# A change to a kernel

A Trainium2 kernel in raw Bass. Each change is traced through the code before it is run; then its result is given, and at the end why.

## The inputs

From the reference program:

~~~python
kernel_name = 'mk_conv_seq_d2_conv_nchw16_r2_356d16'
_drawn_inputs = setup_inputs
def setup_inputs(seed: int=0):
    np.random.seed(seed)
    _w = jnp.asarray
    def _rec_inputs():
        import jax
        import jax.numpy as jnp
        _gk = jax.random.key(seed)
        x = -7.109e-05 + 0.9999 * jax.random.normal(jax.random.fold_in(_gk, 1), (1, 16, 1024, 1024), jnp.float32)
        return x
    x = _rec_inputs()
    def _L0_conv_setup():
        import jax, jax.numpy as jnp
        import numpy as np
        EPS = 1e-06
        key = jax.random.key(seed)
        k0, k1, k2 = jax.random.split(key, 3)
        B, H, S, MW = (1, 16, 1024, 32)
        x = jax.random.normal(k0, (B, H, S, S), dtype=jnp.float32)
        W1 = jax.random.normal(k1, (1, MW), dtype=jnp.float32)
        b1 = jnp.zeros((MW,), dtype=jnp.float32)
        W2 = jax.random.normal(k2, (MW, H), dtype=jnp.float32) * (1.0 / np.sqrt(MW))
        b2 = jnp.zeros((H,), dtype=jnp.float32)
        c = jnp.float32(0.1)
        L_multiplier = jnp.float32(1.0)
        init_L = jnp.float32(512.0)
        return {'x': x, 'W1': W1, 'b1': b1, 'W2': W2, 'b2': b2, 'c': c, 'L_multiplier': L_multiplier, 'init_L': init_L}
    _L0_conv_all = _L0_conv_setup()
    _L0_conv_in = {k: v for k, v in _L0_conv_all.items() if k in ('W1', 'b1', 'W2', 'b2', 'c', 'L_multiplier', 'init_L')}
    del _L0_conv_all
    def _L1_conv_setup():
        import jax, jax.numpy as jnp
        import numpy as np
        B, N, T, S = (1, 16, 1024, 1024)
        G, I = (1, 2)
        M = N // G
        key = jax.random.key(seed)
        ks = jax.random.split(key, 8)
        return {'inputs': jax.random.normal(ks[0], (B, N, T, S), dtype=jnp.float32), 'qw1': jax.random.normal(ks[1], (B, T, G, I, M), dtype=jnp.float32) * 0.05, 'qw2': jax.random.normal(ks[2], (B, T, G, I, M), dtype=jnp.float32) * 0.05, 'kw1': jax.random.normal(ks[3], (B, S, G, I, M), dtype=jnp.float32) * 0.05, 'kw2': jax.random.normal(ks[4], (B, S, G, I, M), dtype=jnp.float32) * 0.05, 'qdd': jax.random.normal(ks[5], (B, T, G, M), dtype=jnp.float32) * 0.05, 'kdd': jax.random.normal(ks[6], (B, S, G, M), dtype=jnp.float32) * 0.05, 'w': jax.random.normal(ks[7], (G, M, M), dtype=jnp.float32) * 0.02}
    _L1_conv_all = _L1_conv_setup()
    _L1_conv_in = {k: v for k, v in _L1_conv_all.items() if k in ('qw1', 'qw2', 'kw1', 'kw2', 'qdd', 'kdd', 'w')}
    del _L1_conv_all
    return {'x': x, 'L0_conv_W1': _L0_conv_in['W1'], 'L0_conv_b1': _L0_conv_in['b1'], 'L0_conv_W2': _L0_conv_in['W2'], 'L0_conv_b2': _L0_conv_in['b2'], 'L0_conv_c': _L0_conv_in['c'], 'L0_conv_L_multiplier': _L0_conv_in['L_multiplier'], 'L0_conv_init_L': _L0_conv_in['init_L'], 'L1_conv_qw1': _L1_conv_in['qw1'], 'L1_conv_qw2': _L1_conv_in['qw2'], 'L1_conv_kw1': _L1_conv_in['kw1'], 'L1_conv_kw2': _L1_conv_in['kw2'], 'L1_conv_qdd': _L1_conv_in['qdd'], 'L1_conv_kdd': _L1_conv_in['kdd'], 'L1_conv_w': _L1_conv_in['w']}
def setup_inputs(seed=0):
    import zlib
    import numpy as np
    out = dict(_drawn_inputs(seed))
    spreads = {'L0_conv_b1': (0.0, 0.1), 'L0_conv_b2': (0.0, 0.1)}
    factors = {'L1_conv_qw1': 4.033, 'L1_conv_qw2': 4.011, 'L1_conv_kw1': 3.98, 'L1_conv_kw2': 3.996}
    for name, (base, spread) in spreads.items():
        noise = np.random.default_rng([zlib.crc32(name.encode()), seed]).standard_normal(out[name].shape)
        drawn = base * np.exp(spread * noise) if base else spread * noise
        out[name] = jnp.asarray(drawn.astype(out[name].dtype))
    for name, factor in factors.items():
        out[name] = (out[name] * factor).astype(out[name].dtype)
    return out
~~~

## The kernel

This version passes the check below. Lines that stand in the diff are not repeated here, as marked.

~~~python
import concourse.bass as bass
from concourse import mybir
F32 = mybir.dt.float32
ALU = mybir.AluOpType
ACT = mybir.ActivationFunctionType
P = 128
H = 16
S = 1024
W = 128
BLOCKS = S // W
REGIONS = S // W
HALF = REGIONS // 2
GS = 2
GROUPS = BLOCKS // GS
GP = H * GS
HID = 32
SLOTS = P // HID
ROWS = 8
TILES = W // ROWS
COLS = ROWS * W
BANK = 512
# ... lines 22 to 37 stand in the diff
    a_mats = nc.dram_tensor("a_mats", (REGIONS, CHUNKS, H, H, CHUNK), F32, kind="Internal").ap()
    b_mats = nc.dram_tensor("b_mats", (BLOCKS, H, H, W), F32, kind="Internal").ap()
    from contextlib import ExitStack
    with ExitStack() as ctx:
        def sb(name, shape):
            return ctx.enter_context(nc.sbuf_tensor(name, shape, F32))
        def sem(name):
            return ctx.enter_context(nc.semaphore(name))
        y = sb("y", [P, W // 2, W, 2])
        x_stage = sb("x_stage", [P, XSLOTS, XROWS, W])
        mixed = sb("mixed", [P, W, W])
        mats_b = sb("mats_b", [P, GS * H * W])
        mats_a = [sb(f"mats_a{i}", [P, GS * H * CHUNK]) for i in range(2)]
        hidden = sb("hidden", [P, RING, COLS])
        log_table = sb("log_table", [P, TABLE])
        row_scale = sb("row_scale", [P, S])
        w2_blocks = sb("w2_blocks", [P, 2, P])
        w2_rows = sb("w2_rows", [P, H])
        ident = sb("ident", [P, P])
        a_inputs = sb("a_inputs", [P, 896])
        w1_col = sb("w1_col", [P, 1])
        b1_col = sb("b1_col", [P, 1])
        b2_col = sb("b2_col", [P, 2])
        relu_b1 = sb("relu_b1", [P, 1])
        zero_col = sb("zero_col", [P, 1])
        slot_col = sb("slot_col", [P, 1])
        c_col = sb("c_col", [P, 1])
        thr_col = sb("thr_col", [P, 3])
        spare_b = mixed[:].rearrange("p t s -> p (t s)")
        spare_a = hidden[:].rearrange("p r c -> p (r c)")
        comp = {"a": spare_a[:, 0:2048], "b": spare_b[:, 0:2048]}
        term = {"a": spare_a[:, 2048:4096], "b": spare_b[:, 2048:4096]}
        turned = {"a": spare_a[:, 2048:4096], "b": spare_b[:, 4096:6144]}
        first = {"a": a_inputs[:, 0:256], "b": spare_b[:, 6144:6400]}
        second = {"a": a_inputs[:, 256:512], "b": spare_b[:, 6400:6656]}
        diag = {"a": a_inputs[:, 512:640], "b": spare_b[:, 6656:6784]}
        w_eye = a_inputs[:, 640:896]
        main = ctx.enter_context(nc.psum_tensor("main", [P, 2, COLS], F32))
        bias = ctx.enter_context(nc.psum_tensor("bias", [P, 2, COLS], F32))
        weights_in = {"a": sem("weights_in_a"), "b": sem("weights_in_b")}
        consts_in = sem("consts_in")
        w2_in = sem("w2_in")
        w1_in = sem("w1_in")
        b2_in = sem("b2_in")
        zeroed = sem("zeroed")
        mats_zeroed = sem("mats_zeroed")
        indices_made = sem("indices_made")
        ident_made = sem("ident_made")
        dve_step = sem("dve_step")
        w2_placed = sem("w2_placed")
        logs_wanted = sem("logs_wanted")
        logs_made = sem("logs_made")
        tables_made = sem("tables_made")
        comp_made = sem("comp_made")
        a_transposed = sem("a_transposed")
        a_turned = sem("a_turned")
        mats_out = {"a": sem("mats_out_a"), "b": sem("mats_out_b")}
        relu_b1_made = sem("relu_b1_made")
        table_loaded = sem("table_loaded")
        const_bias_made = sem("const_bias_made")
        const_bias_read = sem("const_bias_read")
        x_in = [sem(f"x_in{i}") for i in range(XSLOTS)]
        a_in = [sem(f"a_in{i}") for i in range(2)]
        b_in = sem("b_in")
        nd_ready = sem("nd_ready")
        hidden_ready = sem("hidden_ready")
        hidden_used = sem("hidden_used")
        y_ready = sem("y_ready")
        y_const_ready = sem("y_const_ready")
        main_ready = sem("main_ready")
        main_taken = sem("main_taken")
# ... lines 109 to 155 stand in the diff
        @block.sync
        def _(sp):
            def load_compact(part, v1, v2, vd):
                for dst, src in ((first[part], v1), (second[part], v2)):
                    sp.dma_start(dst.rearrange("p (b i) -> p b i", b=BLOCKS),
                                 src.rearrange("o (b p) g i m -> p (o b) (g i m)", p=P)).then_inc(weights_in[part], DMA)
                sp.dma_start(diag[part].rearrange("p (b m) -> p b m", b=BLOCKS),
                             vd.rearrange("o (b p) g m -> p (o b) (g m)", p=P)).then_inc(weights_in[part], DMA)
# ... lines 164 to 170 stand in the diff
                t0 = k * W + i * XROWS
                for b in range(BLOCKS):
                    sp.dma_start(of_block(x_stage, XSLOTS * XROWS * W, b, slot * XROWS * W, [[1, XROWS * W]]),
                                 x[0, :, t0:t0 + XROWS, b * W:(b + 1) * W]).then_inc(x_in[slot], DMA)
            def load_mats_a(q):
                if q >= 2:
                    sp.wait_ge(main_ready, a_tiles_through(q - 2))
                for b in range(BLOCKS):
                    sp.dma_start(of_block(mats_a[q % 2], GS * H * CHUNK, b, b % GS * CHUNK, [[GS * CHUNK, H], [1, CHUNK]]),
                                 a_mats[q // CHUNKS, q % CHUNKS]).then_inc(a_in[q % 2], DMA)
            def load_mats_b():
                for b in range(BLOCKS):
                    sp.dma_start(of_block(mats_b, GS * H * W, b, b % GS * W, [[GS * W, H], [1, W]]),
                                 b_mats[b]).then_inc(b_in, DMA)
            def save_mats(part):
                for half in range(2):
                    sp.wait_ge(main_taken if part == "b" else a_turned, half + 1)
                    src = turned[part][:, half * COLS:(half + 1) * COLS]
                    m = slice(half * (H // 2), (half + 1) * (H // 2))
                    if part == "b":
                        dst = b_mats[:, m].rearrange("b m n j -> (m n) b j")
                        src = src.rearrange("p (b j) -> p b j", b=BLOCKS)
                    else:
                        dst = a_mats[:, :, m].rearrange("k c m n e -> (m n) (k c) e")
                        src = src.rearrange("p (kc e) -> p kc e", e=CHUNK)
                    sp.dma_start(dst, src).then_inc(mats_out[part], DMA)
            sp.dma_start(c_col[:], c.partition_broadcast(P)).then_inc(consts_in, DMA)
            sp.dma_start(thr_col[:, 0:1], L_mult.partition_broadcast(P)).then_inc(consts_in, DMA)
            sp.dma_start(thr_col[:, 1:2], init_L.partition_broadcast(P)).then_inc(consts_in, DMA)
            for col, vector in ((w1_col, W1), (b1_col, b1)):
                sp.dma_start(col[:, 0:1], bass.AP(vector.tensor, vector.offset, [[0, SLOTS], [1, HID], [1, 1]]))\
                    .then_inc(w1_in, DMA)
            sp.dma_start(w2_rows[:], bass.AP(W2.tensor, W2.offset, [[0, SLOTS], [H, HID], [1, H]])).then_inc(w2_in, DMA)
            for g in range(GROUPS):
                sp.dma_start(b2_col[GP * g:GP * (g + 1), 0:1],
                             bass.AP(b2.tensor, b2.offset, [[1, H], [0, GS], [1, 1]])).then_inc(b2_in, DMA)
            load_compact("b", kw1, kw2, kdd)
            load_x(0)
            load_x(1)
            load_compact("a", qw1, qw2, qdd)
            sp.dma_start(w_eye, w.rearrange("g m n -> g (m n)").partition_broadcast(P)).then_inc(weights_in["a"], DMA)
            for q in range(2, XSLOTS):
                load_x(q)
            save_mats("b")
            sp.wait_ge(mats_out["b"], 2 * DMA)
            sp.wait_ge(mats_zeroed, 3)
            load_mats_b()
            for q in range(XSLOTS, XCHUNKS + XSLOTS):
                load_x(q)
            save_mats("a")
            sp.wait_ge(mats_out["a"], 2 * DMA)
# ... lines 222 to 242 stand in the diff
                           allow_small_or_imprecise_dtypes=True).then_inc(indices_made, 1)
            pool.wait_ge(indices_made, 1)
            for q in range(SLOTS):
                nc.gpsimd.iota(slot_col[HID * q:HID * (q + 1), :], pattern=[[1, 1]], base=W * q,
                               channel_multiplier=0, allow_small_or_imprecise_dtypes=True).then_inc(indices_made, 1)
            pool.wait_ge(indices_made, SLOTS + 1)
            nc.gpsimd.memset(ident[:], 0.0).then_inc(ident_made, 1)
            pool.wait_ge(ident_made, 1)
            nc.gpsimd.affine_select(out=ident[:], in_=ident[:], compare_op=ALU.not_equal, fill=1.0, base=0,
                                    pattern=[[-1, P]], channel_multiplier=1).then_inc(ident_made, 1)
            pool.wait_ge(ident_made, 2)
            for i in range(2):
                nc.gpsimd.memset(mats_a[i][:], 0.0).then_inc(mats_zeroed, 1)
            pool.wait_ge(tables_made, 1)
            pool.wait_ge(logs_made, 2)
            for k in range(REGIONS):
# ... lines 259 to 272 stand in the diff
                            hidden_tile(h).rearrange("p (j s) -> p j s", j=ROWS),
                            bass.AP(logs.tensor, logs.offset, [list(logs.ap[0]), [1, ROWS], [1, W]]),
                            bass.AP(scales.tensor, scales.offset, [list(scales.ap[0]), [1, ROWS], [0, W]]),
                            ALU.mult).then_inc(nd_ready, 1)
        @block.scalar
        def _(act):
            act.wait_ge(zeroed, 1)
            nc.scalar.activation(relu_b1[:], zero_col[:], ACT.Ln, bias=1.0).then_inc(table_loaded, 1)
            act.wait_ge(logs_wanted, 1)
            nc.scalar.activation(row_scale[:, 0:W], row_scale[:, 0:W], ACT.Ln, bias=1.0, scale=c_col[:, 0:1])\
                .then_inc(logs_made, 1)
            act.wait_ge(logs_wanted, 2)
            nc.scalar.activation(log_table[:], log_table[:], ACT.Ln, bias=1.0, scale=c_col[:, 0:1]).then_inc(logs_made, 1)
            nc.scalar.activation(row_scale[:, W:], row_scale[:, W:], ACT.Ln, bias=1.0, scale=c_col[:, 0:1])\
                .then_inc(logs_made, 1)
            act.wait_ge(w1_in, 2 * DMA)
            act.wait_ge(table_loaded, 1)
# ... lines 290 to 317 stand in the diff
                    if k == 0:
# ... lines 319 to 346 stand in the diff
            def step(instruction):
                steps[0] += 1
                instruction.then_inc(dve_step, 1)
                dve.wait_ge(dve_step, steps[0])
            def absolute(ap):
                return dve.scalar_tensor_tensor(out=ap, in0=ap, scalar=-1.0, in1=ap, op0=ALU.mult, op1=ALU.max)
            dve.memset(zero_col[:], 0.0).then_inc(zeroed, 1)
            dve.memset(w2_blocks[:], 0.0).then_inc(zeroed, 1)
            dve.wait_ge(consts_in, 3 * DMA)
            step(absolute(c_col[:]))
            step(dve.tensor_tensor(thr_col[:, 2:3], thr_col[:, 0:1], thr_col[:, 1:2], ALU.mult))
            step(absolute(thr_col[:, 2:3]))
            dve.wait_ge(indices_made, SLOTS + 1)
            dve.tensor_scalar(row_scale[:, 0:W], log_table[:, W - 1:2 * W - 1], thr_col[:, 2:3], None, ALU.max)\
               .then_inc(logs_wanted, 1)
            step(dve.tensor_scalar(row_scale[:, W:], log_table[:, 2 * W - 1:], thr_col[:, 2:3], None, ALU.max))
            dve.tensor_scalar(log_table[:], log_table[:], slot_col[:, 0:1], 0.0, ALU.subtract, ALU.max)\
               .then_inc(logs_wanted, 1)
            dve.wait_ge(w2_in, DMA)
            dve.wait_ge(zeroed, 2)
            for q in range(SLOTS):
                at = q // GS * GP + q % GS
                rows_q = w2_rows[HID * q:HID * (q + 1), :]
                dve.tensor_copy(bass.AP(w2_blocks, HID * q * 2 * P + at, [[2 * P, HID], [P + P // 2, 2], [GS, H]]),
                                rows_q.unsqueeze(1).to_broadcast([HID, 2, H])).then_inc(w2_placed, 1)
            def square(ap):
                return ap.rearrange("p (b m n) -> p b m n", b=BLOCKS, m=H)
            def rank_one(part, i, dst):
                shape = [P, BLOCKS, H, H]
                u = first[part].rearrange("p (b i m) -> p b i m", b=BLOCKS, i=2)[:, :, i, :]
                v = second[part].rearrange("p (b i m) -> p b i m", b=BLOCKS, i=2)[:, :, i, :]
                return dve.tensor_tensor(square(dst), u.unsqueeze(3).to_broadcast(shape),
                                         v.unsqueeze(2).to_broadcast(shape), ALU.mult)
            def diagonal(ap, blocks):
                return bass.AP(ap.tensor, ap.offset, [list(ap.ap[0]), [H * H, blocks], [H + 1, H]])
            def compact(part):
                dve.wait_ge(weights_in[part], DMA * (3 + (part == "a")))
                if part == "a":
                    eye = diagonal(w_eye, 1)
                    step(dve.tensor_scalar(eye, eye, 1.0, None, ALU.add))
                rank_one(part, 0, comp[part])
                step(rank_one(part, 1, term[part]))
                step(dve.tensor_tensor(comp[part], comp[part], term[part], ALU.add))
                if part == "a":
                    whole = comp[part].rearrange("p (b f) -> p b f", b=BLOCKS)
                    step(dve.tensor_tensor(whole, whole, w_eye.unsqueeze(1).to_broadcast([P, BLOCKS, H * H]), ALU.add))
                on = diagonal(comp[part], BLOCKS)
                dve.tensor_tensor(on, on, diag[part].rearrange("p (b m) -> p b m", b=BLOCKS), ALU.add)\
                   .then_inc(comp_made, 1)
            def invert(part):
                step(dve.tensor_scalar(row_scale[:, part], row_scale[:, part], EPS, None, ALU.add))
                step(dve.reciprocal(row_scale[:, part], row_scale[:, part]))
                dve.tensor_scalar(row_scale[:, part], row_scale[:, part], w1_col[:, 0:1], None, ALU.mult)\
                   .then_inc(tables_made, 1)
            dve.wait_ge(logs_made, 1)
            dve.wait_ge(w1_in, 2 * DMA)
            invert(slice(0, W))
            dve.wait_ge(b2_in, GROUPS * DMA)
            step(dve.tensor_copy(b2_col[:, 1:2], b2_col[:, 0:1]))
            dve.wait_ge(const_bias_made, 1)
            dve.tensor_tensor(b2_col[P // 2:, 1:2], b2_col[P // 2:, 0:1], bias[P // 2:, 1, 0:1], ALU.add)\
               .then_inc(const_bias_read, 1)
            dve.wait_ge(const_bias_read, 1)
            compact("b")
            def finish_tile(k, T):
# ... lines 412 to 449 stand in the diff
            compact("a")
            for half in range(2):
# ... lines 452 to 462 stand in the diff
                pe.wait_ge(comp_made, 1 + (part == "a"))
                for half in range(2):
                    for b in range(BLOCKS):
                        at = (2 * b + half) * P
                        mm = pe.transpose(psum[:, half, b * P:(b + 1) * P], comp[part][:, at:at + P], ident[:])
                    mm.then_inc(ready, 1)
            pe.wait_ge(ident_made, 2)
            pe.wait_ge(w2_placed, SLOTS)
            pe.wait_ge(relu_b1_made, 1)
            for g in range(2):
                mm = pe.matmul(bias[:, 1, 0:1], w2_blocks[:, g, :], relu_b1[:, 0:1], start=(g == 0), stop=(g == 1))
            mm.then_inc(const_bias_made, 1)
            pe.wait_ge(const_bias_read, 1)
            def of_group(g):
# ... lines 477 to 524 stand in the diff
                    pe.wait_ge(y_const_ready, (k + 1) * XCHUNKS)
                if k == 0:
                    pe.wait_ge(b_in, PER_LOAD)
                for C in range(TILES):
# ... lines 529 to 539 stand in the diff
def kernel(**inputs):
    import numpy as np
    import concourse.bacc as bacc
    from concourse.bass_utils import run_bass_kernel_spmd
    nc = bacc.Bacc("TRN2", target_bir_lowering=False, num_devices=1, dynamic_dma_scratch_size=SMALL_SCRATCH)
    arrays, args = {}, []
    for name in _INS:
        a = np.ascontiguousarray(inputs[name])
        if a.ndim < 2 and a.size == 1:
            a = a.reshape(1, 1)
        arrays[f"in_{name}"] = a
        args.append(nc.dram_tensor(f"in_{name}", a.shape, mybir.dt.from_np(a.dtype), kind="ExternalInput").ap())
    result = nc.dram_tensor("out_mixed", (1, H, S, S), F32, kind="ExternalOutput").ap()
    build(nc, *args, result)
    r = run_bass_kernel_spmd(nc, [arrays], core_ids=[0])
    return r.results[0]["out_mixed"]
~~~

## The check

Each version is built for the chip and then run in the instruction-level simulator with its race detector on. The run must end, and the outputs must be finite and agree with the reference within bounds. A version can fail by a data race, a semaphore race, a deadlock, NaN or inf, wrong values, a read of memory that it has not written, or a refusal by the build. The simulator fills memory that was never written with NaN and refuses most reads of bytes that still belong to an earlier tile.

## Change 1, to the kernel above

~~~diff
--- before.py
+++ after.py
@@ -22,16 +22,17 @@
 CHUNK = 32
 CHUNKS = W // CHUNK
 TPC = CHUNK // ROWS
-XROWS = 16
-XTILES = XROWS // ROWS
+SET = CHUNK // 2
+XROWS = SET
 XCHUNKS = W // XROWS
 XSLOTS = 5
-LAG = 6
+LAG = 4
 RING = 4
 SETUP_TILES = 2
 TABLE = S + W - 1
 DMA = 16
 PER_LOAD = BLOCKS * DMA
+PER_STORE = 2 * BLOCKS * DMA
 EPS = 1e-6
 SMALL_SCRATCH = 1024
 def build(nc, x, W1, b1, W2, b2, c, L_mult, init_L, qw1, qw2, kw1, kw2, qdd, kdd, w, out):
@@ -109,47 +110,55 @@
         out_done = [sem(f"out_done{i}") for i in range(CHUNKS)]
         def groups_of(k):
             return 1 if k < HALF else 2
-        def hidden_index(k, T, g):
+        def bias_row(n):
+            return n // TPC * CHUNK + (n % 2) * SET + (n % TPC // 2) * ROWS
+        def hidden_index(k, n, g):
             before = sum(TILES * groups_of(r) for r in range(k))
-            return before + T * groups_of(k) + g
-        def row_by_row(k, T, g):
-            return groups_of(k) == 2 and g == 1 and T % 4 == 3
-        def nd_count(k, T, g):
-            return 1 + sum(not row_by_row(r, U, f) for r in range(k + 1) for U in range(TILES)
-                           for f in range(groups_of(r)) if (r, U, f) < (k, T, g))
+            return before + n * groups_of(k) + g
         def hidden_tile(index):
             return hidden[:, index % RING, :]
         def b_tile(k, C):
             return SETUP_TILES + k * (2 * TILES) + C
         def a_tile(k, T):
             return SETUP_TILES + k * (2 * TILES) + TILES + T
-        def bias_index(k, T):
-            return k * TILES + T
+        def bias_index(k, n):
+            return k * TILES + n
         def chunk_index(k, cc):
             return k * CHUNKS + cc
         def a_tiles_through(q):
             return a_tile(q // CHUNKS, (q % CHUNKS) * TPC + TPC - 1) + 1
-        def x_index(k, T):
-            return k * XCHUNKS + T // XTILES
-        def x_landed(k, T):
-            q = x_index(k, T)
+        def x_index(k, row):
+            return k * XCHUNKS + row // XROWS
+        def x_landed(k, row):
+            q = x_index(k, row)
             return x_in[q % XSLOTS], (q // XSLOTS + 1) * PER_LOAD
+        def bias_done(q):
+            k, i = q // XCHUNKS, q % XCHUNKS
+            return bias_index(k, i // 2 * TPC + 2 + i % 2) + 1
         low_half, high_half = slice(0, P // 2), slice(P // 2, P)
+        def place(t):
+            h, a, r, e = t // 64, t // 32 % 2, t // 16 % 2, t % 16
+            return 32 * r + 16 * a + e, h
         def y_rows(into, first_row, n):
-            return y[into, first_row % (W // 2):first_row % (W // 2) + n, :, first_row // (W // 2)]
-        def x_rows(of, k, T, top, n):
-            at = T % XTILES * ROWS + top
-            return x_stage[of, x_index(k, T) % XSLOTS, at:at + n, :]
+            i, h = place(first_row)
+            return y[into, i:i + n, :, h]
+        def x_rows(of, k, first_row, n):
+            at = first_row % XROWS
+            return x_stage[of, x_index(k, first_row) % XSLOTS, at:at + n, :]
         def mixed_place(t):
-            return 2 * (t % (W // 2)) + t // (W // 2)
+            i, h = place(t)
+            return 2 * i + h
         def mixed_rows(first_row, n):
             return bass.AP(mixed, mixed_place(first_row) * W, [[W * W, P], [2 * W, n], [1, W]])
+        def tile_row(T, r):
+            return T // TPC * CHUNK + r * SET + T % TPC * (ROWS // 2)
         def of_block(tensor, pitch, b, offset, dims):
             start = (b // GS) * GP + b % GS
             return bass.AP(tensor, start * pitch + offset, [[GS * pitch, H]] + dims)
-        def store_block(eng, k, cc, b):
-            return eng.dma_start(out[0, :, k * W + cc * CHUNK:k * W + (cc + 1) * CHUNK, b * W:(b + 1) * W],
-                                 of_block(mixed, W * W, b, mixed_place(cc * CHUNK) * W, [[2 * W, CHUNK], [1, W]]))
+        def store_set(eng, k, cc, b, r):
+            first_row = cc * CHUNK + r * SET
+            return eng.dma_start(out[0, :, k * W + first_row:k * W + first_row + SET, b * W:(b + 1) * W],
+                                 of_block(mixed, W * W, b ^ (GS * r), mixed_place(first_row) * W, [[2 * W, SET], [1, W]]))
         def phase_steps():
             return [(s if s < TILES else None, s - LAG if s >= LAG else None) for s in range(TILES + LAG)]
         block = ctx.enter_context(nc.Block())
@@ -164,7 +173,7 @@
             def load_x(q):
                 k, i = q // XCHUNKS, q % XCHUNKS
                 if q >= XSLOTS:
-                    sp.wait_ge(y_ready, (q - XSLOTS + 1) * XTILES)
+                    sp.wait_ge(y_ready, bias_done(q - XSLOTS))
                     if (q - XSLOTS) // XCHUNKS < HALF:
                         sp.wait_ge(y_const_ready, q - XSLOTS + 1)
                 slot = q % XSLOTS
@@ -222,21 +231,21 @@
             load_mats_a(0)
             load_mats_a(1)
             for k in range(REGIONS):
-                for s, (T, U) in enumerate(phase_steps()):
+                for T, n in phase_steps():
                     if T is not None and T % TPC == TPC - 1:
                         q = chunk_index(k, T // TPC) + 2
                         if q < REGIONS * CHUNKS:
                             load_mats_a(q)
-                    if T is not None and T % TPC == TPC - 1:
                         sp.wait_ge(main_taken, a_tile(k, T) + 1)
                         for b in range(BLOCKS):
-                            store_block(sp, k, T // TPC, b).then_inc(out_done[T // TPC], DMA)
-                    if U is not None and U % XTILES == XTILES - 1:
-                        q = x_index(k + 1, U) + XSLOTS
+                            for r in range(2):
+                                store_set(sp, k, T // TPC, b, r).then_inc(out_done[T // TPC], DMA)
+                    if n is not None and n % TPC >= 2:
+                        q = x_index(k + 1, bias_row(n)) + XSLOTS
                         if q < REGIONS * XCHUNKS:
                             load_x(q)
             for cc in range(CHUNKS):
-                sp.wait_ge(out_done[cc], REGIONS * PER_LOAD)
+                sp.wait_ge(out_done[cc], REGIONS * PER_STORE)
         @block.gpsimd
         def _(pool):
             nc.gpsimd.iota(log_table[:], pattern=[[1, TABLE]], base=-(W - 1), channel_multiplier=0,
@@ -259,14 +268,12 @@
                 if k == 1:
                     pool.wait_ge(tables_made, 2)
                     pool.wait_ge(mats_out["a"], 2 * DMA)
-                for T in range(TILES):
+                for n in range(TILES):
                     for g in range(groups_of(k)):
-                        if row_by_row(k, T, g):
-                            continue
-                        h = hidden_index(k, T, g)
+                        h = hidden_index(k, n, g)
                         if h >= RING:
                             pool.wait_ge(hidden_used, h - RING + 1)
-                        t0 = k * W + T * ROWS
+                        t0 = k * W + bias_row(n)
                         logs = log_table[:, t0 - SLOTS * W * g:t0 - SLOTS * W * g + ROWS]
                         scales = row_scale[:, t0:t0 + ROWS]
                         nc.gpsimd.tensor_tensor(
@@ -290,28 +297,18 @@
             nc.scalar.activation(relu_b1[:], b1_col[:], ACT.Relu).then_inc(relu_b1_made, 1)
             nc.scalar.activation(mats_b[:], zero_col[:].to_broadcast([P, GS * H * W]), ACT.Copy)\
                 .then_inc(mats_zeroed, 1)
-            def make_hidden(k, T):
+            def make_hidden(k, n):
                 for g in range(groups_of(k)):
-                    h = hidden_index(k, T, g)
-                    if row_by_row(k, T, g):
-                        act.wait_ge(hidden_used, h - RING + 1)
-                        t0 = k * W + T * ROWS
-                        for j in range(ROWS):
-                            at = t0 - SLOTS * W * g + j
-                            one = nc.scalar.activation(hidden_tile(h)[:, j * W:(j + 1) * W], log_table[:, at:at + W],
-                                                       ACT.Relu, bias=b1_col[:, 0:1], scale=row_scale[:, t0 + j:t0 + j + 1])
-                        one.then_inc(hidden_ready, 1)
-                    else:
-                        act.wait_ge(nd_ready, nd_count(k, T, g))
-                        nc.scalar.activation(hidden_tile(h), hidden_tile(h), ACT.Relu, bias=b1_col[:, 0:1])\
-                            .then_inc(hidden_ready, 1)
-            def add_const_bias(k, T):
-                landed, count = x_landed(k, T)
+                    h = hidden_index(k, n, g)
+                    act.wait_ge(nd_ready, h + 1)
+                    nc.scalar.activation(hidden_tile(h), hidden_tile(h), ACT.Relu, bias=b1_col[:, 0:1])\
+                        .then_inc(hidden_ready, 1)
+            def add_const_bias(k, row):
+                landed, count = x_landed(k, row)
                 act.wait_ge(landed, count)
-                top = T // XTILES * XROWS
                 if k:
-                    act.wait_ge(main_ready, a_tile(k - 1, T) + 1)
-                nc.scalar.activation(y_rows(high_half, top, XROWS), x_rows(high_half, k, T // XTILES * XTILES, 0, XROWS),
+                    act.wait_ge(main_ready, a_tile(k - 1, row // CHUNK * TPC + TPC - 1) + 1)
+                nc.scalar.activation(y_rows(high_half, row, XROWS), x_rows(high_half, k, row, XROWS),
                                      ACT.Identity, bias=b2_col[high_half, 1:2]).then_inc(y_const_ready, 1)
             def take_b(k, C):
                 if C == 0:
@@ -319,28 +316,30 @@
                         act.wait_ge(mats_out["b"], 2 * DMA)
                     else:
                         for cc in range(CHUNKS):
-                            act.wait_ge(out_done[cc], k * PER_LOAD)
+                            act.wait_ge(out_done[cc], k * PER_STORE)
                 act.wait_ge(main_ready, b_tile(k, C) + 1)
                 nc.scalar.activation(mixed[:, :, C * ROWS:(C + 1) * ROWS],
                                      main[:, C % 2, :].rearrange("p (s t) -> p t s", s=ROWS),
                                      ACT.Copy).then_inc(main_taken, 1)
-            for T in range(TILES):
-                make_hidden(0, T)
-                if T == 0:
+            for n in range(TILES):
+                make_hidden(0, n)
+                if n == 0:
                     act.wait_ge(const_bias_read, 1)
-                if T % XTILES == XTILES - 1:
-                    add_const_bias(0, T)
+                if n % TPC == TPC - 1:
+                    for r in range(2):
+                        add_const_bias(0, n // TPC * CHUNK + r * SET)
             for k in range(REGIONS):
                 for C in range(TILES):
                     take_b(k, C)
                 for s in range(TILES + LAG):
                     if k + 1 < REGIONS:
-                        U = s - LAG + 1
-                        if 0 <= U < TILES:
-                            make_hidden(k + 1, U)
-                        U = s - LAG
-                        if groups_of(k + 1) == 1 and U >= 0 and U % XTILES == XTILES - 1:
-                            add_const_bias(k + 1, U)
+                        n = s - LAG + 1
+                        if 0 <= n < TILES:
+                            make_hidden(k + 1, n)
+                        n = s - LAG
+                        if groups_of(k + 1) == 1 and n >= 0 and n % TPC == TPC - 1:
+                            for r in range(2):
+                                add_const_bias(k + 1, n // TPC * CHUNK + r * SET)
         @block.vector
         def _(dve):
             steps = [0]
@@ -412,38 +411,43 @@
                 if T == 0:
                     dve.wait_ge(main_taken, b_tile(k, TILES - 1) + 1)
                 dve.wait_ge(main_ready, a_tile(k, T) + 1)
-                at = mixed_rows(T * ROWS, ROWS)
-                dve.tensor_tensor(at, main[:, T % 2, :].rearrange("p (t s) -> p t s", t=ROWS), at, ALU.add).then_inc(main_taken, 1)
+                for r in range(2):
+                    at = mixed_rows(tile_row(T, r), ROWS // 2)
+                    add = dve.tensor_tensor(at, main[:, T % 2, r * BANK:(r + 1) * BANK]
+                                            .rearrange("p (t s) -> p t s", s=W), at, ALU.add)
+                add.then_inc(main_taken, 1)
             def falling(half, first_col, first_partition, partitions, n_rows):
                 return bass.AP(bias, first_partition * 2 * COLS + half * COLS + first_col + W - 1,
                                [[2 * COLS, partitions], [W, n_rows], [-1, W]])
-            def add_bias(k, T):
-                landed, count = x_landed(k, T)
+            def add_bias(k, n):
+                row = bias_row(n)
+                landed, count = x_landed(k, row)
                 dve.wait_ge(landed, count)
                 groups = groups_of(k)
-                dve.wait_ge(hidden_used, hidden_index(k, T, groups - 1) + 1)
-                row = T * ROWS
+                dve.wait_ge(hidden_used, hidden_index(k, n, groups - 1) + 1)
+                if k:
+                    dve.wait_ge(main_ready, a_tile(k - 1, n // TPC * TPC + n % TPC // 2 * 2 + 1) + 1)
                 if groups == 2:
-                    dve.scalar_tensor_tensor(out=y_rows(slice(0, P), row, ROWS), in0=falling(T % 2, 0, 0, P, ROWS),
-                                             scalar=b2_col[:, 0:1], in1=x_rows(slice(0, P), k, T, 0, ROWS),
+                    dve.scalar_tensor_tensor(out=y_rows(slice(0, P), row, ROWS), in0=falling(n % 2, 0, 0, P, ROWS),
+                                             scalar=b2_col[:, 0:1], in1=x_rows(slice(0, P), k, row, ROWS),
                                              op0=ALU.add, op1=ALU.add).then_inc(y_ready, 1)
                 else:
-                    for n in range(2):
-                        top = n * (ROWS // 2)
+                    for half in range(2):
+                        top = row + half * (ROWS // 2)
                         add = dve.scalar_tensor_tensor(
-                            out=y_rows(low_half, row + top, ROWS // 2),
-                            in0=falling(T % 2, n * BANK, n * (P // 2), P // 2, ROWS // 2),
-                            scalar=b2_col[low_half, 0:1], in1=x_rows(low_half, k, T, top, ROWS // 2),
+                            out=y_rows(low_half, top, ROWS // 2),
+                            in0=falling(n % 2, half * BANK, half * (P // 2), P // 2, ROWS // 2),
+                            scalar=b2_col[low_half, 0:1], in1=x_rows(low_half, k, top, ROWS // 2),
                             op0=ALU.add, op1=ALU.add)
                     add.then_inc(y_ready, 1)
-            for T in range(TILES):
-                add_bias(0, T)
-                if T == 1:
+            for n in range(TILES):
+                add_bias(0, n)
+                if n == 1:
                     for half in range(2):
                         dve.wait_ge(main_ready, half + 1)
                         dve.tensor_copy(turned["b"][:, half * COLS:(half + 1) * COLS], main[:, half, :])\
                            .then_inc(main_taken, 1)
-                if T == 4:
+                if n == 4:
                     dve.wait_ge(logs_made, 3)
                     invert(slice(W, S))
             dve.wait_ge(hidden_used, TILES)
@@ -452,11 +456,11 @@
                 dve.wait_ge(a_transposed, half + 1)
                 dve.tensor_copy(turned["a"][:, half * COLS:(half + 1) * COLS], bias[:, half, :]).then_inc(a_turned, 1)
             for k in range(REGIONS):
-                for T, U in phase_steps():
+                for T, n in phase_steps():
                     if T is not None:
                         finish_tile(k, T)
-                    if U is not None and k + 1 < REGIONS:
-                        add_bias(k + 1, U)
+                    if n is not None and k + 1 < REGIONS:
+                        add_bias(k + 1, n)
         @block.tensor
         def _(pe):
             def transposes(part, psum, ready):
@@ -477,48 +481,50 @@
                 return slice(GP * g, GP * (g + 1))
             def weights(tensor, g, n, at):
                 return bass.AP(tensor, GP * g * GP * n + at, [[GP * n, GP], [n, GP]])
-            def staggered(j, g):
-                return (j + (ROWS // 2) * (g % 2)) % ROWS
             def a_rows(k, T):
                 q = chunk_index(k, T // TPC)
                 if T % TPC == 0:
                     pe.wait_ge(a_in[q % 2], (q // 2 + 1) * PER_LOAD)
                 pe.wait_ge(main_taken, a_tile(k, T) - 1)
-                for i in range(ROWS):
-                    for g in range(GROUPS):
-                        j = staggered(i, g)
-                        t = T * ROWS + j
-                        mm = pe.matmul(main[of_group(g), T % 2, j * W:(j + 1) * W],
-                                       weights(mats_a[q % 2], g, CHUNK, T % TPC * ROWS + j),
-                                       y[of_group(g), t % (W // 2), :, t // (W // 2)], start=True, stop=True)
+                for e in range(ROWS // 2):
+                    for r in range(2):
+                        t = tile_row(T, r) + e
+                        i, h = place(t)
+                        at = r * BANK + e * W
+                        for g in range(GROUPS):
+                            mm = pe.matmul(main[of_group(g ^ r), T % 2, at:at + W],
+                                           weights(mats_a[q % 2], g, CHUNK, t % CHUNK),
+                                           y[of_group(g), i, :, h], start=True, stop=True)
                 mm.then_inc(main_ready, 1)
             def b_columns(k, C):
                 pe.wait_ge(main_taken, b_tile(k, C) - 1)
-                for i in range(ROWS):
-                    for g in range(GROUPS):
-                        j = staggered(i, g)
-                        mm = pe.matmul(main[of_group(g), C % 2, j * W:(j + 1) * W],
-                                       weights(mats_b, g, W, C * ROWS + j),
-                                       y[of_group(g), :, C * ROWS + j, :], start=True, stop=True)
+                for j in range(ROWS):
+                    for r in range(2):
+                        col = (j + r * (ROWS // 2)) % ROWS
+                        at = col * W + r * (W // 2)
+                        for g in range(GROUPS):
+                            mm = pe.matmul(main[of_group(g ^ r), C % 2, at:at + W // 2],
+                                           weights(mats_b, g, W, C * ROWS + col),
+                                           y[of_group(g), r * 32:r * 32 + 32, C * ROWS + col, :], start=True, stop=True)
                 mm.then_inc(main_ready, 1)
-            def bias_tile(k, T):
+            def bias_tile(k, n):
                 groups = groups_of(k)
-                if bias_index(k, T) >= 2:
-                    pe.wait_ge(y_ready, bias_index(k, T) - 1)
-                if bias_index(k, T) in (TILES, TILES + 1):
+                if bias_index(k, n) >= 2:
+                    pe.wait_ge(y_ready, bias_index(k, n) - 1)
+                if bias_index(k, n) in (TILES, TILES + 1):
                     pe.wait_ge(a_turned, 2)
-                pe.wait_ge(hidden_ready, hidden_index(k, T, groups - 1) + 1)
+                pe.wait_ge(hidden_ready, hidden_index(k, n, groups - 1) + 1)
                 for at in range(0, COLS, BANK):
                     for g in range(groups):
                         into = low_half if (g if groups == 2 else at // BANK) == 0 else high_half
-                        mm = pe.matmul(bias[into, T % 2, at:at + BANK], w2_blocks[:, g, P // 2 * g:P // 2 * (g + 1)],
-                                       hidden_tile(hidden_index(k, T, g))[:, at:at + BANK], start=True, stop=True)
+                        mm = pe.matmul(bias[into, n % 2, at:at + BANK], w2_blocks[:, g, P // 2 * g:P // 2 * (g + 1)],
+                                       hidden_tile(hidden_index(k, n, g))[:, at:at + BANK], start=True, stop=True)
                         if at == COLS - BANK:
                             mm.then_inc(hidden_used, 1)
-            for T in range(TILES):
-                if T == 2:
+            for n in range(TILES):
+                if n == 2:
                     transposes("b", main, main_ready)
-                bias_tile(0, T)
+                bias_tile(0, n)
             for k in range(REGIONS):
                 pe.wait_ge(y_ready, bias_index(k, TILES - 1) + 1)
                 if groups_of(k) == 1:
@@ -529,11 +535,11 @@
                     b_columns(k, C)
                     if k == 0 and C == 8:
                         transposes("a", bias, a_transposed)
-                for T, U in phase_steps():
+                for T, n in phase_steps():
                     if T is not None:
                         a_rows(k, T)
-                    if U is not None and k + 1 < REGIONS:
-                        bias_tile(k + 1, U)
+                    if n is not None and k + 1 < REGIONS:
+                        bias_tile(k + 1, n)
 _INS = ["x", "L0_conv_W1", "L0_conv_b1", "L0_conv_W2", "L0_conv_b2", "L0_conv_c", "L0_conv_L_multiplier",
         "L0_conv_init_L", "L1_conv_qw1", "L1_conv_qw2", "L1_conv_kw1", "L1_conv_kw2", "L1_conv_qdd", "L1_conv_kdd",
         "L1_conv_w"]
~~~

### Trace

1. The hunks in order.
- Constants: `SET`=16, `XROWS`=16, `LAG` 6→4, `PER_STORE`=256.
- Helpers: `bias_row`, `bias_done`, `place`, `tile_row`, `store_set`; `row_by_row` and `nd_count` go.
- SP: waits of `load_x`, stores into `out`, `out_done` totals.
- Pool: `hidden` tiles follow `bias_row`, none skipped.
- ACT: `make_hidden`, `add_const_bias`, `take_b` waits, loop triggers.
- DVE: `finish_tile` in two adds, `add_bias` by `bias_row` with a new wait.
- PE: `a_rows` and `b_columns` write `main` at group `g ^ r`; `bias_tile` is renamed inside.

2. Is `place` a bijection? `i = 32*r + 16*a + e`, with `h = t // 64`. Row 0 gives (0,0), row 16 gives (32,0), row 32 gives (16,0), row 48 gives (48,0), row 64 gives (0,1), row 127 gives (63,1). Every (i,h) occurs once, and 16 rows of one set are consecutive in i. `y_rows` is called with 8, 4 or 16 rows that never leave a set. `bias_row(n)` for n=0..3 gives 0, 16, 8, 24; n=4 gives 32; n=15 gives 96+16+8=120. All 128 rows are covered in eights.

3. B product. For r the moving operand is `y[of_group(g), r*32:r*32+32, col, :]`, 32×2=64 elements. Its output is 64 columns at `col*W + r*64`, on group `g^r`. Element order is 2i+h, which equals `mixed_place`. `take_b` copies it to `mixed[:, p, col]` on the same partitions. So set r of block group g rests on group g^r. `col = (j+4r)%8` visits all eight columns for both r. The addresses never overlap, and no matmul crosses a bank.

4. A product. T=0: r=0 reads rows 0–3, r=1 rows 16–19. T=5: 36–39 and 52–55. T=15: 108–111 and 124–127. The weight index `t % CHUNK` is 12..15 or 28..31 at T=15, inside the 32 loaded. Output goes to bank r of the `T % 2` half. `finish_tile` reads `r * BANK` and adds to `mixed_rows(tile_row(T, r), 4)`, start 2i+h, step 2W, on all partitions. The group swap agrees with B. Each DVE add has one PSUM input and one SBUF input, so it is legal. The single increment is on the second add; the Trainium skill calls this engine's queue in-order with a drain, and the two adds touch disjoint banks and rows. PE's release of the half after the second add therefore covers the first.

5. Store. `b ^ (GS*r)` turns block 0 into block 2 for r=1: start partition 32, group 1. Block 7 becomes 5: group 2, as g=3 gives 3^1=2. The AP takes 16 rows at step 2W from `mixed_place(first_row)`. Rows of chunk cc come from tiles 4cc..4cc+3, and SP waits `main_taken` for tile 4cc+3. Sixteen DMAs of 16 give 256 = `PER_STORE` per region and chunk. ACT waits `k * PER_STORE` before overwriting `mixed`; at the end 2048 is awaited. `a_in` already reaches 16·128=2048, so the magnitude is not new.

6. Can x be overwritten early? Chunk i is used by n=4c+r and 4c+2+r (c=i//2, r=i%2). `bias_done` yields the index of 4c+2+r, plus 1: i=0 gives 3, i=1 gives 4, i=7 gives 16. DVE raises `y_ready` in n order, so both uses precede. The ACT reader is covered by `y_const_ready >= q-XSLOTS+1`; its calls run in row order 0,16,32, eight per region. SP's prologue loads q through 12; at k=0, n=2 gives chunk 8+5=13, n=3 gives 14, n=15 gives 20. At k=1, n=2 gives 21. No gap and no duplicate.

7. Can y be overwritten while A of the previous region reads it? `add_bias(k, 0)` writes rows 0–7, read by A tiles 0 and 1; it waits for tile 1. n=3 writes rows 24–31, tiles 2 and 3; it waits for tile 3. n=15 waits for tile 15. With LAG 4, PE has issued `a_rows` T=4 before `bias_tile` n=0, so the wait can be met. `add_const_bias` waits for tile 4c+3, also issued earlier. B's reads come before those A tiles in PE order, and the TensorE page says matmuls complete in program order.

8. Does LAG 4 or the new order deadlock? ACT makes hidden n=0 at s=3, n=1 at s=4. Pool fills ring slots after `hidden_used >= h-RING+1`, and `nd_ready` now has one increment per h, so `h + 1` is exact. With two groups the ring holds two tiles; PE consumes tile n before n+2 is needed. ACT's constant add at s=7 waits for A tile 3, which depends on DVE and `a_in`, not on later ACT work. SP at s=6 waits for `y_ready` of tile n=2, which DVE and PE reach in that step with chunks 8 to 12 already loaded. In the setup, n=9 needs chunk 5, whose load waits for `y_ready` 3 and `y_const_ready` 1; ACT supplies the latter after its n=3. No cycle appears.

9. Setup overlap: `spare_a` lies in `hidden`. The removed per-row path leaves Pool as the only first writer, and Pool still waits `mats_out["a"]` at k=1. The bias PSUM wait on `a_turned` for indices 16 and 17 is kept. These hold.

10. PE row tiles. With `g ^ r`, row tile g now writes quadrants g and g^1. Do two row tiles meet in one bank × quadrant? In A, bank 0 of a half is always r=0 and bank 1 always r=1, so each quadrant of a bank has one row tile. In B at j=0..3, r=0 uses bank 0 and r=1 bank 1; at j=4..7 they exchange. Around j=3 r=1 (col 7, bank 1) and j=4 r=0 (col 4, bank 1) quadrant 0 is written by row tile 1, then by row tile 0, three matmuls later, with no semaphore between. The PSUM page warns that two row tiles in one bank × quadrant at once collide. The bytes are disjoint (col 7, upper 64 against col 4, lower 64), and starts and ends stay in program order, but that does not exclude an overlap of a few ns. This stays an open risk: a byte-level race check sees nothing, while a bank check by row tile could.

11. Flags. Every new matmul is `start=True, stop=True` on fresh columns, so clearing bits in the same bank harms no open sum.

12. Weighing. Addresses, counts, waits and group swaps agree throughout. The riskiest new access is `main[of_group(g ^ r), C % 2, at:at + W // 2]` at the j=3→4 turn; `col = (j + r * (ROWS // 2)) % ROWS` separates the banks elsewhere but not there. A pass is the forecast, with a PSUM bank conflict as the main alternative.

Verdict before the run: it passes the check (chance of passing: 77 in 100).

### Result

The version failed with a data race.

~~~text
PsumBankConflict: PSUM bank conflict (core 0): PE WRITE(main) and the earlier PE WRITE(main) both use PSUM bank 1, partitions 0-31, and nothing orders them: the earlier instruction is PE instruction #80 and engine PE is only synchronized with PE instructions through #50. PSUM collision: two Tensor Engine matmuls from different row tiles (stationary operands at SBUF partitions 32 and 0, tiling mode 32x32) write the same PSUM bank quadrant (partitions 0-31 and 0-31) without ordering. The PE array runs different row tiles of one tiling mode concurrently; on trn2 this is NRT error 1004 (PSUM_COLLISION) at 4 or more fp32 columns per matmul and silently wrong sums at 1-2 columns.
Prior Instruction I-3837 :  PE Matmult out=[dt.float32@main_set+960:[[2048, 32], [1, 64]]] in=[dt.float32@y_set+532494:[[16384, 32], [256, 32], [1, 2]], dt.float32@mats_b_set+131079:[[4096, 32], [128, 32]]] start_tensor_calc=True stop_tensor_calc=True tile_size=(32, 32) tile_position=(32, 0) 
Current Instruction I-3840 :  PE Matmult out=[dt.float32@main_set+512:[[2048, 32], [1, 64]]] in=[dt.float32@y_set+8:[[16384, 32], [256, 32], [1, 2]], dt.float32@mats_b_set+4:[[4096, 32], [128, 32]]] start_tensor_calc=True stop_tensor_calc=True tile_size=(32, 32) tile_position=(0, 0) 
~~~

## Trying a fix

Step 10 found this: prior write `main_set+960` is column 7, r=1, from row tile 1; current `main_set+512` is column 4, r=0, from row tile 0. Both use bank 1, partitions 0-31. Packing `b_columns` by r gives each bank quadrant a single row tile; `take_b` must unpack it.

~~~diff
--- before.py
+++ after.py
@@ -319,6 +319,6 @@
                             act.wait_ge(out_done[cc], k * PER_STORE)
                 act.wait_ge(main_ready, b_tile(k, C) + 1)
-                nc.scalar.activation(mixed[:, :, C * ROWS:(C + 1) * ROWS],
-                                     main[:, C % 2, :].rearrange("p (s t) -> p t s", s=ROWS),
+                nc.scalar.activation(mixed[:, :, C * ROWS:(C + 1) * ROWS].rearrange("p (r t) s -> p r t s", r=2),
+                                     main[:, C % 2, :].rearrange("p (r s t) -> p r t s", r=2, s=ROWS),
                                      ACT.Copy).then_inc(main_taken, 1)
             for n in range(TILES):
@@ -502,5 +502,5 @@
                     for r in range(2):
                         col = (j + r * (ROWS // 2)) % ROWS
-                        at = col * W + r * (W // 2)
+                        at = r * BANK + col * (W // 2)
                         for g in range(GROUPS):
                             mm = pe.matmul(main[of_group(g ^ r), C % 2, at:at + W // 2],
~~~

Eight columns of 64 fill each 512-element bank. In both products bank r, quadrant q now belongs only to row tile `q ^ r`, across tiles as well. `take_b` restores row place `64*r + t` for column s. Waits, counts and storage stay unchanged. The new risk is the activation's four-dimensional pattern, or a later fault hidden by this early stop; both seem less likely than a pass. Chance of passing: 88 in 100.

The patched version passed the check.

The patched version passed, which confirms that its new bank layout and the four-dimensional copy in `take_b` agree; it was not run on a chip. The patch cures the fault: bank r holds only set r, so each bank quadrant has one row tile. It adds no wait and keeps the group swap. The rotation in `col` stays, though bank separation no longer needs it. Neither hunk was run alone.

## Why change 1 failed

The PSUM page of the Trainium skill gives the rule, and the message applies it: matmuls from different row tiles of one tiling mode must not write one PSUM bank × quadrant unordered. Before the change, `main[of_group(g), ...]` took its product from group g in both `a_rows` and `b_columns`, so each quadrant had a single row tile, whatever `staggered` chose.

A chip is exposed too: the PSUM page reports error 1004 for such writes at four or more fp32 columns, and here there are 64. Whether this pair overlaps on a chip was not tried.

The trace in hindsight. Step 10 found the exact place: "quadrant 0 is written by row tile 1, then by row tile 0, three matmuls later, with no semaphore between". It then left it as "an open risk", on the doubt whether the check models row tiles, and step 12 forecast a pass.

The evidence in hand was enough. The PSUM page states the rule and its measured error, and the TensorE page starts matmuls of different tiles about 4 ns apart. One of 64 columns streams for about 27 ns at 2.4 GHz before its drain, so three matmuls of distance guarantee no separation. Ordered starts and ends do not make execution exclusive.

The arithmetic on `col` recurs in every B tile, and in bank 0 as well: j=3, r=0 writes columns 384 to 447, then j=4, r=1 writes 64 to 127 from the other row tiles. The fault should have ranked far above a pass. Steps 3 and 4, on the addresses and the group swaps, hold.

To carry over. When a change alters which PE row tile writes which PSUM bank or quadrant, list the row tiles that write each bank × quadrant over the whole order of the matmuls. Writes by two different row tiles of one tiling mode to one bank × quadrant, with no wait or explicit drain that orders them, are a fault, even when their columns are disjoint.
